# A change to a kernel

A Trainium2 kernel in raw Bass. Each change is traced through the code before it is run; then its result is given, and at the end why.

## The inputs

From the reference program:

~~~python
kernel_name = 'mk_cond_resid_d4_seqx_r2_c4d35f'
~~~

The reference program's inputs, by name, type and shape:

~~~text
x: float32 [16, 512, 512]
cond_1024: float32 [16, 512]
L0_cond_W1: float32 [512, 512]
L0_cond_b1: float32 [512]
L0_cond_W2: float32 [512, 512]
L0_cond_b2: float32 [512]
L1_cond_Wx: float32 [512, 512]
L1_cond_Wh: float32 [512, 512]
L1_cond_b: float32 [512]
L2_cond_W_f: float32 [512, 512]
L2_cond_b_f: float32 [512]
L2_cond_W_i: float32 [512, 512]
L2_cond_b_i: float32 [512]
L2_cond_W_h: float32 [512, 512]
L2_cond_b_h: float32 [512]
L3_cond_base_layer: float32 [512, 512]
L3_cond_w1: float32 [512, 512]
L3_cond_b1: float32 [512]
L3_cond_w2: float32 [512, 8192]
L3_cond_b2: float32 [8192]
L3_cond_ln_g: float32 [512]
L3_cond_ln_b: float32 [512]
~~~

## The kernel

This version passes the check below. Parts that the changes do not touch are left out, as marked.

~~~python
import itertools
from contextlib import ExitStack
import concourse.bass as bass
from concourse import mybir
P = 128
B, T, D = 16, 512, 512
C = D // P
TS = 32
NBLK = T // TS
TOK = B * TS
RANK = 8
PADB = 32
PAIR = 2 * RANK
EPS2 = 1e-8
XT = 5
KINDS = "xfic"
# ... lines 17 to 20 left out
PW = TOK // PIECES
# ... lines 22 to 34 left out
ACT_WORK = {1: [("x2h", 0), ("x2h", 1)], 2: [("x2h", 2), ("x2h", 3)], 3: [("x", 0), ("g", 3)], 4: [("x", 1)], 6: [("x", 2)], 8: [("x", 3)],
            10: [("f", 0)], 12: [("i", 0)], 13: [("x1h", 0)], 14: [("f", 1)], 16: [("i", 1)], 17: [("x1h", 1)], 19: [("g", 0)], 20: [("f", 2)],
            21: [("x1h", 2)], 22: [("i", 2)], 23: [("g", 1)], 25: [("x1h", 3)], 26: [("f", 3)], 28: [("i", 3)], 29: [("g", 2)]}
# ... lines 38 to 40 left out
DVE_LATE = {0: [("r", 3, 7), ("a", 1)], 1: [("n", 2)], 2: [("p", 1, 0)], 3: [("n", 3)], 4: [("p", 1, 1)], 5: [("p", 2, 0)], 6: [("p", 2, 1)],
            7: [("p", 3, 0)], 8: [("p", 3, 1)], 9: [("a", 2), ("a", 3)], 10: [("b", 0)], 11: [("z", 0)], 12: [("x1", 0), ("y", 0)], 13: [("s", 0)], 14: [("r", 0, 1), ("r", 0, 2)],
            15: [("r", 0, 4), ("r", 0, 5)], 16: [("x1", 1), ("r", 0, 7)], 17: [("s", 1)], 18: [("r", 1, 1), ("r", 1, 2)],
            19: [("r", 1, 4), ("r", 1, 5)], 20: [("x1", 2), ("r", 1, 7)], 21: [("n", 0)], 22: [("p", 0, 0)], 23: [("s", 2)],
            24: [("x1", 3), ("r", 2, 1)], 25: [("r", 2, 3), ("r", 2, 4)], 26: [("r", 2, 6), ("r", 2, 7)], 27: [("n", 1)], 28: [("p", 0, 1)],
            29: [("s", 3)], 30: [("r", 3, 1), ("r", 3, 2)], 31: [("r", 3, 4), ("r", 3, 5)]}
AHEAD = 4
JOINED = 5
def moved_up(table, kinds):
    out = {}
    for t, items in table.items():
        for item in items:
            if t < CARRIED:
                out.setdefault(t, []).append((t, item))
            if item[0] not in kinds and t >= CARRIED:
                out.setdefault(t, []).append((t, item))
            elif item[0] in kinds:
                at = (t if t >= CARRIED else t + TS) - AHEAD
                if at < TS:
                    out.setdefault(at, []).append((at + AHEAD, item))
    return out
ACT_LAST = moved_up(ACT_WORK, "fig")
# ... lines 63 to 87 stand in the diff
SUMS = C * 2 * B
def build(nc, a, out):
    with ExitStack() as ctx:
        def sb(name, shape, dt=F32):
            return ctx.enter_context(nc.sbuf_tensor(name, shape, dt))
        def ps(name, shape):
            return ctx.enter_context(nc.psum_tensor(name, shape, F32))
        def sem(name):
            return ctx.enter_context(nc.semaphore(name))
        x2_d, g_d, n_d = (nc.dram_tensor(s, [B, P, C, T], F32, kind="Internal").ap() for s in ("x2_d", "g_d", "n_d"))
        xa_d = nc.dram_tensor("xa_d", [RANK, B, D], F32, kind="Internal").ap()
        xb_d = nc.dram_tensor("xb_d", [B, RANK, D], F32, kind="Internal").ap()
        xs_d = nc.dram_tensor("xs_d", [B, 2, RANK, D], F32, kind="Internal").ap()
        ident = sb("ident", [P, P])
        condT = sb("condT", [P, C, PADB])
        xt = [sb(f"xt{q}", [P, C, TOK]) for q in range(XT)]
        xw = [sb(f"xw{q}", [P, TS, C, B]) for q in range(2)]
        hbuf = sb("hbuf", [P, RING * OCT, C, B])
        whole = sb("wx_hi", [P, C, D], F32R), sb("wx_lo", [P, C, D], F32R)
        with ExitStack() as early:
            x3h0, x3l0, x3h1, x3l1 = (early.enter_context(nc.sbuf_tensor(s, [P, C, TOK], F32R)) for s in ("x3h0", "x3l0", "x3h1", "x3l1"))
        half = {k: (sb(f"w{k}_h", [P, C, D], F16), sb(f"w{k}_l", [P, C, D], F16)) for k in KINDS}
# ... lines 110 to 114 left out
        x1h, x1l = sb("x1h", [P, C, TOK], F16), sb("x1l", [P, C, TOK], F16)
        with ExitStack() as early:
            stage1, stage2 = (early.enter_context(nc.sbuf_tensor(f"stage{e}", [P, C, D], F32)) for e in (1, 2))
        x2h, x2l = sb("x2h", [P, C, TOK], F16), sb("x2l", [P, C, TOK], F16)
# ... lines 119 to 125 left out
        with ExitStack() as early:
            rawi = early.enter_context(nc.sbuf_tensor("rawi", [P, C, D], F32))
# ... lines 128 to 140 left out
        total, inv, sup = sb("total", [P, 7]), sb("inv", [P, C + NBLK]), sb("sup", [P, C + NBLK])
# ... lines 142 to 147 left out
        ae, scale = sb("ae", [B, D]), sb("scale", [B, B])
# ... lines 149 to 156 left out
        z, z3 = aux[:, 0:P], spare[:, 0:P]
# ... lines 158 to 164 left out
        w1T, w2T, w1h, wx, wh = stage1[:], chunked(xw[1]), xt[2][:], xt[4][:], gates[:, 0:C]
        raw = {"x": wx, "f": xt[3][:], "i": rawi[:], "c": xt[4][:]}
# ... lines 167 to 172 left out
        gin = [xt[1][:], late2[:]]
        nin = [chunked(xw[0]), late1[:]]
        xin = [xt[2][:], xt[3][:]]
        x3hi, x3lo = [x3h0, x3h1], [x3l0, x3l1]
        xlast = xt[(NBLK - 1) % XT]
# ... lines 178 to 190 left out
        s_am, s_bd, s_ws, s_up, s_hx, s_tok = (sem("v_" + s) for s in "s_am s_bd s_ws s_up s_hx s_tok".split())
        d_ring, d_lr = [sem(f"p_d_ring{e}") for e in range(3)], [sem(f"p_d_lr{e}") for e in range(2)]
        (s_id, s_one, s_cols, s_colsT, s_z, s_zc, s_v, s_sg, s_turn, s_turned, s_ln, s_ae, s_mx, s_amx, s_wh, s_bc, s_wxh, s_wxl, s_w3h, s_w3l,
         s_hyp, s_lr) = (
            sem("p_" + s) for s in ("s_id s_one s_cols s_colsT s_z s_zc s_v s_sg s_turn s_turned s_ln s_ae s_mx s_amx s_wh s_bc s_wxh s_wxl s_w3h s_w3l "
                                    "s_hyp s_lr").split())
        (s_x1, s_x1h, s_x1l, s_xp, s_xw, s_rec, s_halves, s_pre, s_h, s_hb, s_hs, s_x2, s_x2h, s_x2l, s_lowd, s_f, s_i, s_c, s_fs, s_is, s_gs, s_r, s_fr,
         s_in, s_g, s_n, s_zero, s_car, s_P, s_X) = (
            sem("r_" + s) for s in ("s_x1 s_x1h s_x1l s_xp s_xw s_rec s_halves s_pre s_h s_hb s_hs s_x2 s_x2h s_x2l s_lowd s_f s_i s_c s_fs s_is s_gs s_r s_fr "
# ... lines 200 to 228 left out
        def _(sp):
            def load_x(q, m):
# ... lines 231 to 234 left out
                sp.dma_start(xt[q % XT][:, m, :], a["x"][q, m]).then_inc(d_x[m], 16)
# ... lines 236 to 243 left out
            def spill_X(b, m):
                sp.wait_ge(s_X, C * b + m + 1)
                sp.dma_start(columns(x2_d, b, m), xt[b % XT][:, m, :].rearrange("p (b t) -> p b t", t=TS)).then_inc(d_X[m], 16)
# ... lines 247 to 256 left out
            def gate_weight(n):
# ... lines 258 to 261 left out
                sp.dma_start(raw["fic"[n]], a[("Wf", "Wi", "Wc")[n]]).then_inc((d_f, d_i, d_c)[n], 16)
            def factors_out(g):
                sp.wait_ge(s_lr, g + 1)
                for e in range(C):
                    src, d0 = lr[g % 2][e * PADB:e * PADB + B], (g % 2 * C + e) * (D // RANK)
                    dst = xa_d.rearrange("r b d -> b r d") if g < 2 else xb_d
                    sp.dma_start(dst[:, :, d0:d0 + D // RANK], src).then_inc(d_lr[g % 2], 16)
# ... lines 269 to 279 left out
            gate_weight(0)
            gate_weight(1)
            for m in range(C):
                load_x(2, m)
            unit(2)
            sp.dma_start(c2s[:], a["c2"]).then_inc(d_c2, 16)
            unit(3)
            unit(4)
            unit(5)
            unit(6)
            factors_out(0)
            for u in range(7, 11):
                unit(u)
            gate_weight(2)
            factors_out(1)
            for u in range(11, 15):
                unit(u)
            factors_out(2)
            unit(15)
# ... lines 299 to 308 stand in the diff
                spill_g(b, 3)
                for m in range(1, C):
                    spill_X(b, m)
                    if m > 1 and b + XT < NBLK:
                        load_x(b + XT, m - 1)
                if b + XT < NBLK:
                    load_x(b + XT, C - 1)
            def within(b):
                spill_g(b, 0)
                spill_n(b, 0)
                spill_g(b, 1)
                spill_n(b, 1)
                spill_X(b, 0)
                spill_g(b, 2)
                if b + XT < NBLK:
                    load_x(b + XT, 0)
            for j in range(1, NBLK):
                if j == NBLK - 1:
                    sp.wait_ge(s_xp, C * NBLK)
# ... lines 328 to 434 left out
        def _(pe):
# ... lines 436 to 438 left out
            def step(j, t):
                pe.wait_ge(s_hs, TS * j + t + 1)
                if j == 0 and t == BOUND_FIRST:
                    bound(0, 7, amax[:, 0:7, :], 6 * C)
                elif j == 0 and t == BOUND_C:
                    bound(35, 1, amax[:, 3:4, :], 7 * C)
                elif 0 < j and j + 2 < NBLK and t == BOUND_STEP:
# ... lines 446 to 461 left out
            def group_part(n, lo, hi, j):
                kind, m = GROUPS[n]
                b = j + 1 if kind == "x" else j - 1
                if lo == 0:
                    bank_free(j, n)
                    if kind == "x":
                        pe.wait_ge(s_x1h, C * (b + 1))
                        pe.wait_ge(s_x1l, C * (b + 1))
                    if b == (2 if kind == "x" else 0):
                        pe.wait_ge(s_w3l, C * (KINDS.index(kind) + 1))
                whi, wlo = whole if kind == "x" and b < 2 else half[kind]
                ahi, alo = ((x1hi, x1lo) if b < 2 else (x1h, x1l)) if kind == "x" else (x2h, x2l)
# ... lines 474 to 533 left out
            for e, k in ((0, 0), (0, 1), (1, 0), (1, 1), (0, 2), (0, 3), (1, 2), (1, 3)):
                pe.wait_ge(s_x1h, k + 1)
                pe.wait_ge((s_wxh, s_wxl)[e], k + 1)
                for m in range(C):
                    nc.tensor.matmul(bank[m][:], whole[e][:, k, m * P:(m + 1) * P], x1hi[:, k, :], start=(k == 0 and e == 0), stop=False)
                if (e, k) == (0, 3):
                    pe.wait_ge(s_ae, 1)
                    for c in range(C):
                        last = nc.tensor.matmul(cols[:, c, :], cent[:, c * P:(c + 1) * P], scale[:], start=True, stop=True)
# ... lines 543 to 553 left out
            dense(aeT, w1h, 2, z3)
            pe.wait_ge(s_x1l, C)
# ... lines 556 to 566 left out
            for t in range(TS):
# ... lines 568 to 571 left out
                if t < len(X_COUNT):
                    for e in range(X_CUTS[t], X_CUTS[t + 1]):
                        group_part(e // GM, e % GM, e % GM + 1, 0)
                if t and t < X_FIRST:
                    keep_clock_first(1 if t in UNITS else 4)
                if t in UNITS:
                    factor_piece(UNITS[t])
# ... lines 579 to 601 left out
            def last_high(n):
                kind, m = LAST_GROUPS[n]
                for k in range(C):
                    if n == 0:
                        pe.wait_ge(s_x2h, C * b + k + 1)
                    for e, w in enumerate(half[kind]):
                        nc.tensor.matmul(bank[n % C][:], w[:, k, m * P:(m + 1) * P], x2h[:, k, :], start=(k == 0 and e == 0), stop=False)
# ... lines 609 to 674 left out
        def _(act):
            unscale = act.alloc_register("unscale")
            def tanh(j, t):
                o = (TS * j + t) // OCT
                act.wait_ge(s_pre, TS * j + t + 1)
                nc.scalar.activation(hs[:, :, 0, :], pre[t % 2][:], ACT.Tanh, scale=unscale).then_inc(s_h, 1)
                nc.scalar.activation(hps, pre[t % 2][:], ACT.Tanh, scale=unscale).then_inc(s_h, 1)
                if t % OCT == 0 and o >= RING:
                    act.wait_ge(s_x2, o - RING + 1)
                nc.scalar.activation(hbuf[:, t % (RING * OCT)], pre[t % 2][:], ACT.Tanh, scale=unscale).then_inc(s_hb, 1)
            def x1_high(q, m):
# ... lines 686 to 688 left out
                nc.scalar.copy((x1hi if q < 2 else x1h)[:, m, :], xt[q % XT][:, m, :]).then_inc(s_x1h, 1)
            def input_products(q, m):
                act.wait_ge(s_xp, C * q + m + 1)
                if q >= 2 and m == 0:
                    act.wait_ge(s_bd, known(q) if q > 2 else 8)
                nc.scalar.activation(xw[q % 2][:, :, m, :].rearrange("p t b -> p b t"), bank[m][:].rearrange("p (b t) -> p b t", t=TS),
                                     ACT.Identity, bias=sbx[:, m:m + 1], scale=whs[:, 2:3] if q < 2 else gscale[:, q, 0:1]).then_inc(s_xw, 1)
            def x2_high(b, m):
                act.wait_ge(s_x2, C * (b + 1))
                if b:
                    act.wait_ge(s_c, C * b)
                else:
                    act.wait_ge(s_hyp, C * C)
                    act.wait_ge(s_up, C + m + 1)
                nc.scalar.copy(x2h[:, m, :], xt[b % XT][:, m, :]).then_inc(s_x2h, 1)
            def gate(b, kind, m, n):
                act.wait_ge(made[kind], C * b + m + 1)
                if kind == "f" and m == 0:
                    act.wait_ge(s_bd, known(b) if b > 2 else 8)
                scale = gscale[:, b, KINDS.index(kind):KINDS.index(kind) + 1]
                if C * b + m >= 2 and not (kind == "i" and b == NBLK - 1 and m >= 2):
                    act.wait_ge(s_g if kind == "f" else s_n, C * b + m - 1)
                if kind == "i":
                    nc.scalar.activation(ivalue(b, m), bank[n % C][:], ACT.Sigmoid, bias=bias["i"][:, m:m + 1], scale=scale).then_inc(s_is, 1)
                else:
                    nc.scalar.activation(fbuf[:, m % 2, :], bank[n % C][:], ACT.Sigmoid, bias=bias["f"][:, m:m + 1], scale=scale)
                    act.wait_ge(s_gs, C * b + m) if C * b + m else act.wait_ge(s_lr, C)
                    if b == NBLK - 2 and m == 0:
                        act.wait_ge(s_xal, 1)
                    nc.scalar.activation(fps, bank[n % C][:], ACT.Sigmoid, bias=bias["f"][:, m:m + 1], scale=scale).then_inc(s_fs, 1)
            def forget_share(b, m):
                act.wait_ge(s_fr, C * b + m + 1)
                if b:
                    act.wait_ge(d_g[m], 16 * b)
                    act.wait_ge(s_P, 2 * (C * (b - 1) + m + 1))
# ... lines 724 to 729 stand in the diff
            def base_high(c):
                act.wait_ge(s_b2, c + 1)
                nc.scalar.copy(bhi[:, c, :], braw[:, c, :]).then_inc(s_bh, 1)
            nc.scalar.dma_start(condT[:], a["condT"]).then_inc(d_cond, 16)
            nc.scalar.dma_start(row[:], a["rows"]).then_inc(d_rows, 16)
            nc.scalar.dma_start(crow, a["cond"]).then_inc(d_crow, 16)
            nc.scalar.dma_start(bias6[:], a["bias"]).then_inc(d_bias, 16)
            def wx_high(k):
                act.wait_ge(d_wx[k], 16)
                nc.scalar.copy(whole[0][:, k, :], wx[:, k, :]).then_inc(s_wxh, 1)
            act.wait_ge(s_z, 1)
            nc.scalar.activation(sg[:], z, ACT.Sigmoid).then_inc(s_sg, 1)
            act.wait_ge(s_ln, 2)
            nc.scalar.activation(ae[:], cent[:], ACT.Square, accum_out=stat[:, 1:2]).then_inc(s_ln, 1)
            wx_high(0)
            act.wait_ge(s_z, 2)
            act.wait_ge(s_v, 1)
            nc.scalar.activation(sg[:], z, ACT.Sigmoid).then_inc(s_sg, 1)
            wx_high(1)
            x1_high(0, 0)
            x1_high(0, 1)
            for k in range(2, C):
                wx_high(k)
                x1_high(0, k)
            act.wait_ge(s_ln, 4)
            nc.scalar.activation(stat[:, 3:4], stat[:, 2:3], ACT.Sqrt).then_inc(s_ln, 1)
            act.wait_ge(s_z, 4)
            act.wait_ge(s_turned, 1)
            nc.scalar.activation(hg[:], z3, ACT.Gelu).then_inc(s_sg, 1)
            nc.scalar.activation(warm[:], ident[:, 0:1], ACT.Sigmoid)
            act.wait_ge(s_wh, 7)
            for m in range(C // 2):
                input_products(0, m)
            act.wait_ge(s_wh, 9)
            act.reg_load(unscale, whs[0:1, 3:4].bitcast(I32))
            act.wait_ge(d_bias, 16)
# ... lines 766 to 773 stand in the diff
                        x1_high(1 if kind == "x1h1" else 2, m)
# ... lines 775 to 783 stand in the diff
                                base_high(m)
                        elif kind == "x":
                            if j + 1 < NBLK:
                                input_products(j + 1, m)
                            elif m == 0:
                                act.wait_ge(s_xat, 1)
                                nc.scalar.copy(xa[:, :, :, 0:RANK], xat.rearrange("p c r b -> p c b r")).then_inc(s_xah, 1)
                            elif m == 1:
                                nc.scalar.copy(xa[:, :, :, RANK:PAIR], xat.rearrange("p c r b -> p c b r")).then_inc(s_xal, 1)
                            elif m == 3:
                                act.wait_ge(d_xb, 16)
                                nc.scalar.copy(xbh.bitcast(F32R), xbraw).then_inc(s_xbh, 1)
                        elif kind == "x2h":
                            x2_high(j - 1, m)
                        elif kind == "g":
                            b = (TS * j + at - CARRIED) // TS - 1
                            if b >= 0:
                                forget_share(b, m)
                        else:
# ... lines 803 to 849 left out
            def put_out(b, t):
# ... lines 851 to 855 left out
                nc.scalar.activation(oout[:, t, :], quarter(b, t)[:], ACT.Copy, scale=itok[:, t:t + 1]).then_inc(s_o, 1)
# ... lines 857 to 903 left out
        def _(pool):
            def x1_low(q, m):
                pool.wait_ge(s_x1h, C * q + m + 1)
                if q < 2:
                    nc.gpsimd.tensor_tensor(x1lo[:, m, :], xt[q % XT][:, m, :], x1hi[:, m, :].bitcast(F32), ALU.subtract).then_inc(s_x1l, 1)
                else:
                    nc.gpsimd.tensor_tensor(x1l[:, m, :], xt[q % XT][:, m, :], x1h[:, m, :], ALU.subtract).then_inc(s_x1l, 1)
            def x2_low(b, m):
                pool.wait_ge(s_x2h, C * b + m + 1)
                nc.gpsimd.tensor_tensor(x2l[:, m, :], xt[b % XT][:, m, :], x2h[:, m, :], ALU.subtract).then_inc(s_x2l, 1)
            def add_h(j, s, lo=0, hi=OCT):
                pool.wait_ge(s_hb, TS * j + OCT * s + hi)
                if s == 0:
                    pool.wait_ge(s_x1l, C * (j + 1))
                    if j:
                        pool.wait_ge(s_bd, known(j) if j > 2 else 8)
                        pool.wait_ge(s_up, C)
                xs = xt[j % XT][:].rearrange("p c (b t) -> p c b t", t=TS)[:, :, :, s * OCT + lo:s * OCT + hi]
                r = s % RING * OCT
                if j:
                    steps = hbuf[:, r + lo:r + hi].rearrange("p t c b -> p (t c b)")
                    nc.gpsimd.tensor_scalar(steps, steps, sup[:, C + j:C + j + 1], None, ALU.mult).then_inc(s_hx, 1)
                    pool.wait_ge(s_hx, C * (j - 1) + s + (2 if lo else 1))
                last = nc.gpsimd.tensor_tensor(xs, xs, hbuf[:, r + lo:r + hi].rearrange("p t c b -> p c b t"), ALU.add)
                if hi == OCT:
                    last.then_inc(s_x2, 1)
            def shares(b, m):
                pool.wait_ge(s_r, PIECES * (C * b + m + 1))
                nc.gpsimd.tensor_tensor(ivalue(b, m), ivalue(b, m), rbuf[:, m % 2, :], ALU.mult).then_inc(s_in, 1)
                nc.gpsimd.tensor_tensor(fbuf[:, m % 2, :], fbuf[:, m % 2, :], rbuf[:, m % 2, :], ALU.mult).then_inc(s_fr, 1)
            def add_P(b, m):
                pool.wait_ge(s_P, 2 * (C * b + m + 1))
                pool.wait_ge(*((s_x2l, C * (b + 1)) if b + 1 < NBLK else (s_lowd, C)))
                xs = xt[b % XT][:, m, :].rearrange("p (b t) -> p b t", t=TS)
                nc.gpsimd.tensor_tensor(xs, xs, pout[:, m, :, 1:SEG], ALU.add).then_inc(s_X, 1)
            def weight_low(n):
                k = KINDS[n // C]
                pool.wait_ge(s_w3h, n + 1)
                nc.gpsimd.tensor_tensor(half[k][1][:, n % C, :], raw[k][:, n % C, :], half[k][0][:, n % C, :], ALU.subtract).then_inc(s_w3l, 1)
            nc.gpsimd.memset(ident[:], 0.0).then_inc(s_id, 1)
            nc.gpsimd.memset(ones[:], 1.0).then_inc(s_one, 1)
            pool.wait_ge(s_id, 1)
            nc.gpsimd.affine_select(out=ident[:], in_=ident[:], compare_op=ALU.not_equal, fill=1.0, base=0,
                                    pattern=[[-1, P]], channel_multiplier=1).then_inc(s_id, 1)
            for c in range(C):
                pool.wait_ge(s_wxh, c + 1)
                nc.gpsimd.tensor_tensor(whole[1][:, c, :], wx[:, c, :], whole[0][:, c, :].bitcast(F32), ALU.subtract).then_inc(s_wxl, 1)
            for m in range(C):
                x1_low(0, m)
            for m in range(C):
# ... lines 954 to 974 stand in the diff
                def low(m):
                    if j + 2 < NBLK:
                        x1_low(j + 2, m)
# ... lines 978 to 983 stand in the diff
                low(1)
                shares(j - 1, 1)
                low(2)
                add_h(j, 2)
                low(3)
                shares(j - 1, 2)
                add_P(j - 1, 0)
                add_h(j, 3)
            def base_low(m):
                pool.wait_ge(s_bh, m + 1)
                nc.gpsimd.tensor_tensor(blo[:, m, :], braw[:, m, :], bhi[:, m, :].bitcast(F32), ALU.subtract).then_inc(s_bl, 1)
            j = NBLK - 1
            add_h(j, 0)
            pool.wait_ge(s_xbh, 1)
            nc.gpsimd.tensor_tensor(xbl.bitcast(F32R), xbraw, xbh, ALU.subtract).then_inc(s_xbl, 1)
            shares(j - 1, 0)
            base_low(0)
            add_h(j, 1)
            shares(j - 1, 1)
# ... lines 1003 to 1011 left out
            def times_n(k):
# ... lines 1013 to 1015 left out
                nc.gpsimd.tensor_tensor(nin[b % 2][:, m, :], nin[b % 2][:, m, :], scan[k % 4], ALU.mult).then_inc(s_u, 1)
# ... lines 1017 to 1027 left out
            def info_share(m):
                pool.wait_ge(s_cb, m + 1)
                pool.wait_ge(s_in, C * last + m + 1)
                nc.gpsimd.tensor_tensor(nst[:, m % 2, :], nst[:, m % 2, :], ibuf[:, m % 2, :], ALU.mult).then_inc(s_n, 1)
# ... lines 1032 to 1070 left out
        def _(dve):
            def x1_gated(q, m):
                dve.wait_ge(d_x[m], 16 * (q + 1))
                if q >= 2 and m == 0:
                    dve.wait_ge(s_bd, known(q) - 3 if q > 2 else 5)
                xs = xt[q % XT][:, m, :].rearrange("p (b t) -> p b t", t=TS)
                gate = gate2 if q < 2 else gate2s
                nc.vector.tensor_tensor(xs, xs, gate[:, m, :].unsqueeze(2).to_broadcast([P, B, TS]), ALU.mult).then_inc(s_x1, 1)
            def greatest(src, to):
                nc.vector.tensor_reduce(to, src, axis=AX.X, op=ALU.max, apply_absolute_value=True).then_inc(s_am, 1)
            def greatest_x(q, m):
                if q < 2:
                    dve.wait_ge(s_x1, C * q + m + 1)
                else:
                    dve.wait_ge(d_x[m], 16 * (q + 1))
                n = C + q if q <= 2 else 7 + q % 2
                greatest(xt[q % XT][:, m, :], amax[:, n, m:m + 1])
            def greatest_weight(n, m):
                if KINDS[n] != "x":
                    dve.wait_ge(d_raw[KINDS[n]], 16)
                greatest(raw[KINDS[n]][:, m, :], amax[:, n, m:m + 1])
            def summed(g, at, n):
                nc.vector.tensor_reduce(total[:, 0:n], bounds[:, at:at + 5 * n].rearrange("p (n e) -> p n e", e=5), axis=AX.X, op=ALU.add).then_inc(s_bd, 1)
            def powers(g, lo, hi):
                part = total[:, 0:hi - lo]
                dve.wait_ge(s_bd, 8 * g + 1)
                nc.vector.tensor_scalar(part.bitcast(I32), part.bitcast(I32), 0x7F800000, None, ALU.bitwise_and).then_inc(s_bd, 1)
                dve.wait_ge(s_bd, 8 * g + 2)
                nc.vector.tensor_scalar(inv[:, lo:hi], part, LOW, TOP, ALU.mult, ALU.min).then_inc(s_bd, 1)
                dve.wait_ge(s_bd, 8 * g + 3)
                nc.vector.tensor_scalar(sup[:, lo:hi].bitcast(I32), inv[:, lo:hi].bitcast(I32), -1, 254 << 23, ALU.mult, ALU.add).then_inc(s_bd, 1)
                dve.wait_ge(s_bd, 8 * g + 4)
            def scaled_gate(q):
                nc.vector.tensor_scalar(gate2s, gate2, sup[:, C + q:C + q + 1], None, ALU.mult).then_inc(s_bd, 1)
            def outer(to, by_kind, by_block):
                shape = [P, 3, C]
                nc.vector.tensor_tensor(to, by_kind.unsqueeze(1).to_broadcast(shape), by_block.unsqueeze(2).to_broadcast(shape), ALU.mult).then_inc(s_bd, 1)
            def first_scales():
                nc.vector.tensor_scalar(inv[:, 0:1], inv[:, 0:1], whs[:, 2:3], None, ALU.mult).then_inc(s_bd, 1)
                dve.wait_ge(s_bd, 6)
                outer(gscale[:, 0:3, :], inv[:, 0:C], inv[:, C:C + 3])
                nc.vector.tensor_tensor(ratio[:, 1:3], inv[:, C:C + 2], sup[:, C + 1:C + 3], ALU.mult).then_inc(s_bd, 1)
            def info_scales():
                powers(1, C - 1, C)
                nc.vector.tensor_scalar(cwide[:], bias["c"], sup[:, C - 1:C], None, ALU.mult).then_inc(s_bd, 1)
                dve.wait_ge(s_bd, 13)
                outer(cbias[:, 0:3, :], cwide[:], sup[:, C:C + 3])
                nc.vector.tensor_copy(ratio[:, 0:1], sup[:, C:C + 1]).then_inc(s_bd, 2)
            def block_scales(q):
# ... lines 1120 to 1137 stand in the diff
                if C * b + m >= 2:
                    dve.wait_ge(s_in, C * b + m - 1)
                    dve.wait_ge(s_fr, C * b + m - 1)
                nc.vector.scalar_tensor_tensor(rbuf[:, m % 2, :], fps, EPS2, ivalue(b, m), ALU.add, ALU.add).then_inc(s_gs, 1)
            def recip(b, m, e, n=1):
                if e == 0:
                    dve.wait_ge(s_gs, C * b + m + 1)
                piece = rbuf[:, m % 2, e * PW:(e + n) * PW]
                nc.vector.reciprocal(piece, piece).then_inc(s_r, n)
            def new_info(b, m, n):
                dve.wait_ge(s_c, C * b + m + 1)
                dve.wait_ge(s_in, C * b + m + 1)
                if 2 * b + m // 2:
                    dve.wait_ge(d_n[m % 2], 16 * (2 * b + m // 2))
                if b == NBLK - 1 and m >= 2:
                    dve.wait_ge(s_nc, 2 * m - 2)
                if m == 0:
                    dve.wait_ge(s_bd, known(b))
                nc.vector.scalar_tensor_tensor(nst[:, m % 2, :], bank[n % C][:], cbias[:, b, m:m + 1], ivalue(b, m),
                                               ALU.add, ALU.mult).then_inc(s_n, 1)
            def carry(b, m, h):
# ... lines 1159 to 1162 left out
                if m == 0 and h == 0:
                    dve.wait_ge(s_bd, known(b))
                nc.vector.tensor_scalar(pz.rearrange("p (b t) -> p b t", t=SEG)[:, :, 0], src, ratio[:, b:b + 1], None, ALU.mult).then_inc(s_car, 1)
            def decay(b, m, h):
# ... lines 1167 to 1172 left out
                nc.vector.tensor_tensor_scan(dst, src, pz, 0.0, ALU.mult, ALU.add).then_inc(s_P, 1)
            def seed(j, t):
                j, t = j + t // TS, t % TS
                if j == NBLK:
                    return
                if t == 0 and j:
                    dve.wait_ge(s_xw, C * (j + 1))
                gate = xw[j % 2][:, t].unsqueeze(2).to_broadcast([P, C, 2, B])
                keep = halves.unsqueeze(1).unsqueeze(3).to_broadcast([P, C, 2, B])
                nc.vector.tensor_tensor(sums[t % 2], gate, keep, ALU.mult)
            def work(j, t, item):
                kind, m = item[0], item[1]
                b = (TS * j + t - CARRIED) // TS - 1
                if kind == "x1":
                    if j + 2 < NBLK:
                        x1_gated(j + 2, m)
                    elif j + 1 == NBLK:
                        if m == 0:
                            dve.wait_ge(d_base, 16)
                        at = slice(m * P, (m + 1) * P)
# ... lines 1193 to 1199 stand in the diff
                    if q < NBLK:
                        if kind == "zr":
                            summed(q - 1, 30 + 5 * j + 5, 1)
                        elif kind == "z":
                            powers(q - 1, C + q, C + q + 1)
                            scaled_gate(q)
                        else:
                            block_scales(q)
                elif b >= 0:
                    if kind == "s":
                        gate_sum(b, m)
                    elif kind == "r":
                        recip(b, m, item[2])
                    elif kind == "n":
                        new_info(b, m, GROUPS.index(("c", m)))
                    elif kind == "k":
                        carry(b, m, item[2])
                    else:
                        decay(b, m, item[2])
            def factors(g):
# ... lines 1220 to 1222 left out
                    dve.wait_ge(d_lr[g % 2], 16 * C)
                nc.vector.tensor_tensor(lr[g % 2], lrp[g % 2][:].rearrange("p (d r) -> p r d", r=RANK),
                                        c2s[:, g, :].rearrange("p (d r) -> p r d", r=RANK), ALU.add).then_inc(s_lr, 1)
            def first_work(item):
                if item[0] == "x11":
                    x1_gated(1, item[1])
                elif item[0] == "x1":
                    x1_gated(2, item[1])
                elif item[0] == "l":
                    factors(item[1])
                elif item[0] == "aw":
                    greatest_weight(item[1], item[2])
                elif item[0] == "ax":
                    greatest_x(item[1], item[2])
                elif item[0] == "zr":
                    summed(item[1], 35 * item[1], 1 if item[1] else 7)
                elif item[0] == "z1":
                    powers(0, 0, 7)
                    scaled_gate(2)
                elif item[0] == "z2":
# ... lines 1243 to 1252 stand in the diff
            nc.vector.memset(hs[:], 0.0).then_inc(s_hs, 1)
            nc.vector.memset(aeT[:], 0.0)
            nc.vector.memset(three[:], 3.0)
            nc.vector.memset(amax[:, C - 1, 0:C], 0.0)
            nc.vector.memset(amax[:, 0:C, 4], WMIN)
            nc.vector.memset(amax[:, C:, 4], XMIN)
            dve.wait_ge(d_crow, 16)
            nc.vector.tensor_reduce(stat[:, 0:1], crow, axis=AX.X, op=ALU.add).then_inc(s_ln, 1)
            dve.wait_ge(s_sg, 1)
            nc.vector.tensor_tensor(hg[:], z, sg[:], ALU.mult).then_inc(s_v, 1)
            dve.wait_ge(s_ln, 1)
            nc.vector.scalar_tensor_tensor(cent[:], stat[:, 0:1].to_broadcast([B, D]), -1.0 / D, crow, ALU.mult, ALU.add).then_inc(s_ln, 1)
            dve.wait_ge(s_turn, 1)
            nc.vector.tensor_copy(hT[:].rearrange("p c b -> p (c b)"), turned).then_inc(s_turned, 1)
            dve.wait_ge(s_ln, 3)
            nc.vector.tensor_scalar(stat[:, 2:3], stat[:, 1:2], 1.0 / D, LN_EPS, ALU.mult, ALU.add).then_inc(s_ln, 1)
            dve.wait_ge(s_turn, 2)
            nc.vector.tensor_scalar(gate2, by_batch, 2.0, None, ALU.add).then_inc(s_turned, 1)
            dve.wait_ge(s_turned, 2)
            for m in range(C):
                x1_gated(0, m)
            for m in range(C):
                greatest_x(0, m)
# ... lines 1276 to 1278 left out
            nc.vector.tensor_scalar(scale[:], ident[0:B, 0:B], stat[:, 0:1], None, ALU.mult).then_inc(s_ae, 1)
# ... lines 1280 to 1283 left out
            nc.vector.tensor_tensor(aeT[:, :, 0:B], cols, gain, ALU.mult).then_inc(s_colsT, 1)
# ... lines 1285 to 1293 left out
            nc.vector.tensor_scalar(whr[:, 3:4], whr[:, 0:1], 2.0 ** -14, None, ALU.mult)
            nc.vector.tensor_scalar(whr[:, 1:2].bitcast(I32), whr[:, 0:1].bitcast(I32), -1, 254 << 23, ALU.mult, ALU.add).then_inc(s_wh, 1)
            dve.wait_ge(s_wh, 4)
            nc.vector.tensor_scalar(whr[:, 2:3], whr[:, 1:2], 2.0 ** 14, None, ALU.mult).then_inc(s_wh, 1)
# ... lines 1298 to 1301 left out
            nc.vector.tensor_scalar(sbx, sbx, whs[:, 2:3], None, ALU.mult).then_inc(s_wh, 1)
            dve.wait_ge(s_wh, 7)
            nc.vector.tensor_scalar(wh_hi, wh, whs[:, 2:3], None, ALU.mult).then_inc(s_wh, 1)
# ... lines 1305 to 1307 left out
            nc.vector.scalar_tensor_tensor(wh_lo, wh, whs[:, 2:3], wh_hi, ALU.mult, ALU.subtract).then_inc(s_wh, 1)
            dve.wait_ge(s_turn, 3)
            nc.vector.tensor_scalar(h0wh[:], by_batch, whs[:, 2:3], None, ALU.mult).then_inc(s_turned, 1)
            for m in range(C // 2, C):
                dve.wait_ge(s_xp, m + 1)
                nc.vector.tensor_scalar(xw[0][:, :, m, :].rearrange("p t b -> p b t"), bank[m][:].rearrange("p (b t) -> p b t", t=TS),
                                        whs[:, 2:3], sbx[:, m:m + 1], ALU.mult, ALU.add).then_inc(s_xw, 1)
            dve.wait_ge(s_xw, C)
            dve.wait_ge(s_turned, 3)
            for j in range(NBLK):
                for t in range(TS):
# ... lines 1319 to 1326 left out
                        nc.vector.tensor_reduce(pre[t % 2][:], sums[t % 2].rearrange("p c a b -> p c b a"), axis=AX.X, op=ALU.add).then_inc(s_pre, 1)
                    seed(j, t + 1)
                    if j == 0:
                        for item in DVE_FIRST_EARLY.get(t, []):
                            first_work(item)
                    elif j + 1 == NBLK:
                        for at, item in DVE_EARLY_LAST.get(t, []):
                            work(j, at, item)
                    else:
                        for item in DVE_EARLY.get(t, []):
                            work(j, t, item)
                    dve.wait_ge(s_h, 2 * (TS * j + t) + 2)
                    nc.vector.tensor_tensor(hs[:, :, 1, :], hps, hs[:, :, 0, :], ALU.subtract).then_inc(s_hs, 1)
                    if j == 0:
                        for item in DVE_FIRST_LATE.get(t, []):
                            first_work(item)
                    elif j + 1 == NBLK:
                        for at, item in DVE_LATE_LAST.get(t, []):
                            work(j, at, item)
# ... lines 1346 to 1359 stand in the diff
                            nc.vector.tensor_copy(itok[part, :], inv[part, C:].rearrange("p (t e) -> p t e", e=C)[:, :, e]).then_inc(s_tok, 1)
                    if j == 1 and t == 10:
                        nc.vector.memset(pz, 0.0).then_inc(s_zero, 1)
                        for e in range(2):
                            dve.wait_ge(d_lr[e], 16 * C * 2)
                        nc.vector.memset(gst[:, :, :, 0], 0.0).then_inc(s_zero, 1)
            def suffix(k):
                b, m = k // C, k % C
                loaded(dve, "g", k)
                if k >= 4:
                    dve.wait_ge(s_u, k - 3)
                elif k == 0:
                    dve.wait_ge(s_one2, 2)
                    dve.wait_ge(s_rec, TS * NBLK)
                nc.vector.tensor_tensor_scan(scan[k % 4][:, ::-1], gin[b % 2][:, m, ::-1], konst[:, 1:2].to_broadcast([P, T]), inv[:, C - 1:C],
                                             ALU.mult, ALU.mult).then_inc(s_S, 1)
            def hidden(k):
                b, m = k // C, k % C
                dve.wait_ge(s_u, k + 1)
# ... lines 1379 to 1381 left out
                nc.vector.tensor_tensor_scan(total, konst[:], nin[b % 2][:, m, :], 0.0, ALU.mult, ALU.add).then_inc(s_H, 1)
# ... lines 1383 to 1397 left out
            for m in range(C):
                dve.wait_ge(s_x2h, C * last + m + 1)
                nc.vector.tensor_tensor(x2l[:, m, :], xlast[:, m, :], x2h[:, m, :], ALU.subtract).then_inc(s_lowd, 1)
# ... lines 1401 to 1438 left out
            for t in (1, 3):
                dve.wait_ge(s_op, NT * (B - 1) + t + 1)
                dve.wait_ge(d_out[t], 16 * (B - 1))
                nc.vector.tensor_scalar(oout[:, t, :], quarter(B - 1, t)[:], itok[:, t:t + 1], None, ALU.mult).then_inc(s_ol, 1)
# ... lines 1443 to 1446 left out
def kernel(**inputs):
# ... lines 1448 to 1472 left out
    for name, view in laid.items():
# ... lines 1474 to 1480 left out
~~~

## The check

Each version is built for the chip and then run in the instruction-level simulator with its race detector on. The run must end, and the outputs must be finite and agree with the reference within bounds. A version can fail by a data race, a semaphore race, a deadlock, NaN or inf, wrong values, a read of memory that it has not written, or a refusal by the build. The simulator fills memory that was never written with NaN and refuses most reads of bytes that still belong to an earlier tile.

## Change 1, to the kernel above

~~~diff
--- before.py
+++ after.py
@@ -63,25 +63,25 @@
 DVE_EARLY_LAST, DVE_LATE_LAST = (moved_up(t, ("x1", "s", "r", "n", "p", "k")) for t in (DVE_EARLY, DVE_LATE))
 UNITS = {3 + (9 * u + 4) // 5: u for u in range(4 * C)}
 X_FIRST = 6
-X_COUNT = [0 if t < X_FIRST else (5 if t not in UNITS else 1 if t in (9, 11, 14) else 0) for t in range(25)]
+X_COUNT = [0 if t < X_FIRST or t in UNITS else 5 if t in (6, 10, 15, 19) else 4 for t in range(30)]
 X_CUTS = list(itertools.accumulate(X_COUNT, initial=0))
 X_DONE = [next(t for t in range(len(X_COUNT)) if X_CUTS[t + 1] >= GM * (m + 1)) for m in range(C)]
-ACT_FIRST = {}
-for _step, _item in ([(2 + m, ("x1h1", m)) for m in range(C)] + [(X_DONE[m] + 2, ("x", m)) for m in range(C)]
-                     + [((16, 18, 18, 19)[n], ("w", n)) for n in range(C)] + [((19, 20, 20, 22)[n], ("w", C + n)) for n in range(C)]
-                     + [((22, 23, 23, 24)[n], ("w", 2 * C + n)) for n in range(C)] + [((24, 25, 25, 27)[m], ("x1h", m)) for m in range(C)]
-                     + [((30, 31, 31, 31)[n], ("w", 3 * C + n)) for n in range(C)]):
-    ACT_FIRST.setdefault(_step, []).append(_item)
-BOUND_FIRST, BOUND_C, BOUND_STEP = 15, 29, 11
+ACT_FIRST = {2: [("x1h1", 0)], 3: [("x1h1", 1)], 4: [("x1h1", 2)], 5: [("x1h1", 3)], 12: [("x", 0)],
+             17: [("u", 0), ("w", 0)], 18: [("u", 1), ("w", 1)], 19: [("x", 1), ("u", 2)], 20: [("w", 2), ("x1h", 0)], 21: [("u", 3), ("w", 3)],
+             22: [("x1h", 1), ("x1h", 2)], 23: [("x1h", 3), ("u", 4)], 24: [("x", 2), ("w", 4)], 25: [("u", 5), ("w", 5)], 26: [("u", 6), ("w", 6)],
+             27: [("u", 7), ("w", 7)], 28: [("up1", 0), ("up1", 1)], 29: [("up1", 2), ("up1", 3)], 30: [("x", 3), ("u", 8)], 31: [("w", 8), ("u", 9)]}
+ACT_SECOND = {0: [("w", 9), ("u", 10)], 1: [("up0", 0), ("x2h", 0)], 2: [("up0", 1), ("x2h", 1)], 3: [("x", 0), ("up0", 2)], 4: [("x", 1), ("x2h", 2)],
+              5: [("up0", 3), ("x2h", 3)], 6: [("x", 2), ("w", 10)], 7: [("u", 11), ("w", 11)], 8: [("x", 3), ("u", 12)], 9: [("w", 12), ("u", 13)],
+              10: [("f", 0)], 11: [("w", 13), ("u", 14)], 12: [("i", 0), ("w", 14)], 13: [("u", 15), ("w", 15)], 14: [("f", 1)], 15: [("x1h", 0)]}
+ACT_SECOND.update({t: items for t, items in ACT_WORK.items() if t > 15})
+BOUND_FIRST, BOUND_C, BOUND_STEP = 15, 30, 11
 DVE_FIRST_EARLY = {BOUND_FIRST: [("zr", 0)], BOUND_C: [("zr", 1)]}
 DVE_FIRST_LATE = {1: [("x11", 0), ("aw", 0, 0)], 2: [("hgT",), ("x11", 1)], 3: [("x11", 2), ("aw", 0, 1)], 4: [("x11", 3), ("aw", 0, 2)],
                   5: [("aw", 0, 3), ("aw", 1, 0)], 6: [("aw", 1, 1), ("aw", 1, 2)], 7: [("aw", 1, 3), ("aw", 2, 0)],
-                  8: [("aw", 2, 1), ("aw", 2, 2)], 9: [("aw", 2, 3), ("ax", 1, 0)], 10: [("ax", 1, 1), ("ax", 1, 2)], 11: [("ax", 1, 3)],
-                  12: [("ax", 2, 0), ("ax", 2, 1)], 13: [("ax", 2, 2), ("ax", 2, 3)], 15: [("z1",)], 16: [("z2",), ("ws", 0), ("ws", 1)],
-                  17: [("ws", 2), ("ws", 3), ("x1", 0)], 18: [("ws", 4), ("ws", 5)], 19: [("ws", 6), ("x1", 1)],
-                  20: [("ws", 7), ("ws", 8), ("ws", 9)], 21: [("x1", 2), ("ws", 10)], 22: [("ws", 11), ("up1", 0), ("up1", 1)],
-                  23: [("up1", 2), ("up1", 3)], 24: [("x1", 3)], 25: [("aw", 3, 0)], 26: [("aw", 3, 1), ("aw", 3, 2)], 27: [("aw", 3, 3)],
-                  29: [("z3",)], 30: [("ws", 12), ("ws", 13), ("ws", 14)], 31: [("ws", 15)]}
+                  8: [("aw", 2, 1), ("aw", 2, 2)], 9: [("aw", 2, 3), ("ax", 1, 0)], 10: [("ax", 1, 1), ("ax", 1, 2)],
+                  12: [("ax", 1, 3), ("ax", 2, 0)], 13: [("ax", 2, 1), ("ax", 2, 2)], 14: [("ax", 2, 3)], 15: [("z1",)], 16: [("z2",)],
+                  17: [("x1", 0)], 19: [("x1", 1)], 20: [("x1", 2)], 21: [("x1", 3)], 27: [("aw", 3, 0), ("aw", 3, 1)],
+                  28: [("aw", 3, 2), ("aw", 3, 3)], 30: [("z3",)]}
 for _g in range(C - 1):
     DVE_FIRST_LATE.setdefault(5 + (9 * (C * _g + C - 1) + 4) // 5, []).append(("l", _g))
 SLOTS = B * C
@@ -299,10 +299,10 @@
             sp.wait_ge(s_w3l, C * 2)
             for m in range(C):
                 load_x(3, m)
+            factors_out(3)
             sp.wait_ge(s_w3l, C * 4)
             for m in range(C):
                 load_x(4, m)
-            factors_out(3)
             def leftovers(b):
                 spill_n(b, 2)
                 spill_n(b, 3)
@@ -724,6 +724,19 @@
                 else:
                     act.wait_ge(s_zero, 2)
                 nc.scalar.activation(gst[:, m, :, 1:SEG], fbuf[:, m % 2, :].rearrange("p (b t) -> p b t", t=TS), ACT.Copy, bias=EPS2).then_inc(s_g, 1)
+            def weight_up(n):
+                k, m = n // C, n % C
+                if n == 0:
+                    act.wait_ge(s_wxl, C)
+                act.wait_ge(s_bd, 4 if k + 1 < len(KINDS) else 12)
+                piece = raw[KINDS[k]][:, m, :]
+                nc.scalar.activation(piece, piece, ACT.Copy, scale=sup[:, k:k + 1]).then_inc(s_ws, 1)
+            def block_up(q, m):
+                if q:
+                    act.wait_ge(s_x1l, 2 * C)
+                else:
+                    act.wait_ge(s_x2, C)
+                nc.scalar.activation(xt[q][:, m, :], xt[q][:, m, :], ACT.Copy, scale=sup[:, C + q:C + q + 1]).then_inc(s_up, 1)
             def weight_high(n):
                 act.wait_ge(s_ws, n + 1)
                 nc.scalar.copy(half[KINDS[n // C]][0][:, n % C, :], raw[KINDS[n // C]][:, n % C, :]).then_inc(s_w3h, 1)
@@ -766,8 +779,12 @@
             for t in range(TS):
                 tanh(0, t)
                 for kind, m in ACT_FIRST.get(t, []):
-                    if kind == "w":
+                    if kind == "u":
+                        weight_up(m)
+                    elif kind == "w":
                         weight_high(m)
+                    elif kind == "up1":
+                        block_up(1, m)
                     elif kind == "x":
                         input_products(1, m)
                     else:
@@ -775,9 +792,15 @@
             for j in range(1, NBLK):
                 for t in range(TS):
                     tanh(j, t)
-                    plan = [(t, item) for item in ACT_WORK.get(t, [])] if j + 1 < NBLK else ACT_LAST.get(t, [])
+                    plan = [(t, item) for item in (ACT_SECOND if j == 1 else ACT_WORK).get(t, [])] if j + 1 < NBLK else ACT_LAST.get(t, [])
                     for at, (kind, m) in plan:
-                        if kind == "x1h":
+                        if kind == "u":
+                            weight_up(m)
+                        elif kind == "w":
+                            weight_high(m)
+                        elif kind == "up0":
+                            block_up(0, m)
+                        elif kind == "x1h":
                             if j + 2 < NBLK:
                                 x1_high(j + 2, m)
                             elif j + 1 == NBLK:
@@ -954,21 +977,22 @@
                 x1_low(1, m)
             add_h(0, 0)
             add_h(0, 1)
-            for n in range(2 * C):
+            for n in range(C):
                 weight_low(n)
+            for m in range(C):
+                x1_low(2, m)
             add_h(0, 2)
-            for n in range(2 * C, 3 * C):
+            for n in range(C, 2 * C + 2):
                 weight_low(n)
-            for m in range(C):
-                x1_low(2, m)
             add_h(0, 3)
-            for n in range(3 * C, 4 * C):
-                weight_low(n)
             for j in range(1, NBLK):
                 if j >= 2:
                     shares(j - 2, 3)
                 for m in range(C):
                     x2_low(j - 1, m)
+                if j == 1:
+                    for n in range(2 * C + 2, 3 * C + 1):
+                        weight_low(n)
                 if j >= 2:
                     for m in range(1, C):
                         add_P(j - 2, m)
@@ -978,6 +1002,9 @@
                 if j + 1 == NBLK:
                     break
                 add_h(j, 0)
+                if j == 1:
+                    for n in range(3 * C + 1, 4 * C):
+                        weight_low(n)
                 low(0)
                 add_h(j, 1)
                 shares(j - 1, 0)
@@ -1120,18 +1147,6 @@
                 nc.vector.tensor_scalar(gscale[:, q, :], inv[:, 0:C], inv[:, C + q:C + q + 1], None, ALU.mult).then_inc(s_bd, 1)
                 nc.vector.tensor_scalar(cbias[:, q, :], cwide[:], sup[:, C + q:C + q + 1], None, ALU.mult).then_inc(s_bd, 1)
                 nc.vector.tensor_tensor(ratio[:, q:q + 1], inv[:, C + q - 1:C + q], sup[:, C + q:C + q + 1], ALU.mult).then_inc(s_bd, 1)
-            def weight_up(n):
-                k, m = n // C, n % C
-                if n == 0:
-                    dve.wait_ge(s_wxl, C)
-                piece = raw[KINDS[k]][:, m, :]
-                nc.vector.tensor_scalar(piece, piece, sup[:, k:k + 1], None, ALU.mult).then_inc(s_ws, 1)
-            def block_up(q, m):
-                if q:
-                    dve.wait_ge(s_x1l, 2 * C)
-                else:
-                    dve.wait_ge(s_x2, C)
-                nc.vector.tensor_scalar(xt[q][:, m, :], xt[q][:, m, :], sup[:, C + q:C + q + 1], None, ALU.mult).then_inc(s_up, 1)
             def gate_sum(b, m):
                 dve.wait_ge(s_fs, C * b + m + 1)
                 dve.wait_ge(s_is, C * b + m + 1)
@@ -1193,7 +1208,7 @@
                         nc.vector.scalar_tensor_tensor(braw[:, m, at], ident[:], 2.0, braw[:, m, at], ALU.mult, ALU.add).then_inc(s_b2, 1)
                 elif kind in ("a", "b"):
                     q = j + (2 if kind == "a" else 3)
-                    if q < NBLK and (q, m) != (3, 1):
+                    if q < NBLK and (q, m) not in ((3, 1), (4, 0)):
                         greatest_x(q, m)
                 elif kind in ("zr", "z", "y"):
                     q = j + 2
@@ -1243,10 +1258,6 @@
                     first_scales()
                 elif item[0] == "z3":
                     info_scales()
-                elif item[0] == "ws":
-                    weight_up(item[1])
-                elif item[0] == "up1":
-                    block_up(1, item[1])
                 else:
                     dve.wait_ge(s_turn, 4)
                     nc.vector.tensor_copy(hgT[:].rearrange("p c b -> p (c b)"), z).then_inc(s_turned, 1)
@@ -1346,14 +1357,13 @@
                     else:
                         for item in DVE_LATE.get(t, []):
                             work(j, t, item)
-                    if j == 1 and t == 1:
-                        for m in range(C):
-                            block_up(0, m)
                     if j == 1 and t == 2:
                         factors(C - 1)
                     if j == 1 and t == 8:
                         for m in range(2):
                             greatest_x(3, m)
+                    if j == 2 and t == 1:
+                        greatest_x(4, 0)
                     if j == NBLK - 2 and t == 9:
                         for e in range(C):
                             part = slice(e * PADB, (e + 1) * PADB)
~~~

### Trace

1. Hunks in order.
 - Tables: X_COUNT covers 30 steps. ACT_FIRST is rewritten and ACT_SECOND added. BOUND_C goes 29→30. DVE_FIRST_LATE loses "ws" and "up1" and shifts "ax", "aw", "x1", "z3".
 - SP: `factors_out(3)` moves before `sp.wait_ge(s_w3l, C * 4)`.
 - ACT gains `weight_up` and `block_up` (raw[], xt[0], xt[1]; s_ws, s_up) and their dispatch.
 - Pool: the `weight_low` calls are spread into j=1, and `x1_low(2, m)` comes earlier.
 - DVE loses both functions and `block_up(0, m)` at j=1; `greatest_x(4, 0)` moves to j=2, t=1.

2. Does X_COUNT still sum to all products? UNITS gives steps 3,5,7,9,11,12,14,16,18,20,21,23,25,27,29,30. The old table has 9 free steps ×5 = 45, plus one each at 9, 11, 14: 48, so GM = 12. The new free steps are 6,8,10,13,15,17,19,22,24,26,28. Four of 5 and seven of 4 make 48. The running sums are 5,9,14,18,23,27,32,36,40,44,48, so groups end at 10, 17, 22, 28. ACT reads them at 12, 19, 24, 30, each after its producer.

3. Bound counts. By DVE step 14: `greatest_x(0)` 4, "aw" 0..2 12, "ax" 1 and 2 8, total 24 = `6 * C`. The last is issued after step 14's hs, and step 15 of PE can get it. "aw" 3 at 27 and 28 gives 28 = `7 * C` before step 30. "zr" and "z3" sit at 30. For q=3 the four calls fall at j=1, t=8 and 9 (36). For q=4 they fall at j=2, t=0, 1, 9, 9 (40). The threshold lines of the j≥1 bound are left out; 36 and 40 are the complete counts.

4. Do the scales exist when ACT reads them? `powers(0, 0, 7)` writes sup as the fourth s_bd increment; `weight_up` waits for 4. For kind c, `powers(1, C - 1, C)` starts after 8, with summed 9, then 10, 11, sup 12: `... else 12`. Block scales sup[C] and sup[C+1] belong to the first call, already waited for by `weight_up(0)` at step 17. These waits cover the reads.

5. In-place scaling of raw and xt. DVE's absolute-max reads precede s_bd = 4 (or 12) through s_am, PE and `summed`. Pool's reads of wx are met by `act.wait_ge(s_wxl, C)`, and xt[1] by `act.wait_ge(s_x1l, 2 * C)`. `weight_high(n)` waits `s_ws, n + 1`, which the same queue has issued: u4 at 23/w4 at 24, u9 at 31/w9 at (1,0), u10 at (1,0)/w10 at (1,6), u15 and w15 at (1,13). `ACT.Copy` with a [P,1] scale is already used in `put_out`; the Trainium skill's ScalarE page allows a per-partition pointer scale. The factors are powers of two, so the values do not change.

6. s_up. up1 makes 1..4, up0 makes 5..8. `x2_high(0, m)` waits `C + m + 1`; up0 m stands before x2h m at t = 1, 2, 3/4 and 5. `add_h(1, ..)` waits `s_up, C`. All increments come from ACT alone.

7. Cycle through Pool? Pool runs add_h(0,1), low 0..3 (w3 at 21), x1_low(2) (x1h at 20, 22, 22, 23), add_h(0,2), low 4..9 (w9 at (1,0)), add_h(0,3). up0 at (1,1) waits `s_x2, C`, and w9 is earlier on ACT. With RING = 2, tanh at (1,0) needs s_x2 3 and (1,8) needs 4: both available. Then x2_low(0) (x2h through t=5), low 10..12 (w12 at t=9), add_h(1,0), low 13..15 (w15 at t=13). tanh(1,16) needs s_x2 5 and is after t=9; tanh(1,24) needs 6, with x1h 0 at t=15. No cycle. RING is not printed; a ring of 1 would block tanh(1,8), but `s % RING` points to more.

8. SP cycle? DVE at (1,10) waits `d_lr[e], 16 * C * 2`, which needs `factors_out(3)`. Left behind `s_w3l` 16 it would wait on w15 at (1,13), a real cycle. The move puts it behind `s_w3l, C * 2` only, met by low 7 (w7 at 27). `factors(C - 1)` runs at (1,2). This closes the loop.
 - `load_x(4)` follows w15, and the first DVE wait on it is now j=2, t=0 and 1, because `(4, 0)` is excluded from "b" at (1,10).

9. gate_weight(2) refills xt[4], shared by raw x and raw c. Its wait lines are left out. If it waits for low 0..3, w3 at 21 serves before unit(11) is needed by PE at 23. DVE's "aw" 3 starts at 27.

10. Does `x1_high(2, m)` at 20..23 block on the block-1 products, which end at PE step 28? Lines 686 to 688 are left out. A guard on s_xp reaching 8 for q = 2 would be a cycle, but x1h has no reader before block 2 (`x1hi if q < 2 else x1h`). The printed lines need no such guard.

11. PE's waits: f for b=0 needs s_w3l 8, i needs 12 (w11 at t=7), c needs 16 (w15 at t=13). ACT takes f at t=10 and i at 12, while DVE takes c first at 21, so the i and c groups can start after their weights. The group steps are left out.

12. Removed ordering. Previously low 8..11 preceded add_h(0,3), so s_x2 = 4 covered Pool's reads of rawi. Now low 10 and 11 follow it. rawi lies in an `early` stack, so later tensors take its bytes. Any tensor written after an i product is covered by `group_part`'s wait for 12. fbuf at (1,10) follows f, where that wait is only for 8, and `memset(pz, 0.0)` at (1,10) shows no wait. Whether fbuf or pz sits on rawi is in lines left out, so no overlap can be charged.

13. ACT_SECOND omits ("g", 3) at t=3; for j=1 that item has b = -1 and did nothing. x at 3, 4, 6, 8, f at 10 and 14, i at 12 and the items after 15 are retained.

14. Weighing: no fault follows from the printed lines. The riskiest new access is Pool's late read of rawi beside writes to reused bytes; for i-dependent buffers the line `pe.wait_ge(s_w3l, C * (KINDS.index(kind) + 1))` closes it. For fbuf and pz the layout is unseen, which leaves a data race as the main residual risk. The forecast is a pass.

Verdict before the run: it passes the check (chance of passing: 66 in 100).

### Result

The version passed the check. It also gave the right result on a Trainium2 chip.

## Why change 1 passed

A near version deadlocked:

~~~text
DeadlockException: Deadlock detected!
simulate(): machine quiescent with 76 timeline(s) still parked — deadlock:
  core 0 I-143: parked on SemWait { wait: SyncWait { sync_type: semaphore, id: 146, ant_name: Some("p_s_w3l"), wait_mode: sem_ge_imm, wait_value: Some(16), wait_reg: None }, receive_overhead_ns: 0 }
  core 0 I-23696: parked on SemWait { wait: SyncWait { sync_type: semaphore, id: 156, ant_name: Some("r_s_pre"), wait_mode: sem_ge_imm, wait_value: Some(44), wait_reg: None }, receive_overhead_ns: 8 }
[cut]
~~~

From that version to this one:

~~~diff
--- before.py
+++ after.py
@@ -300,8 +300,8 @@
             for m in range(C):
                 load_x(3, m)
+            factors_out(3)
             sp.wait_ge(s_w3l, C * 4)
             for m in range(C):
                 load_x(4, m)
-            factors_out(3)
             def leftovers(b):
                 spill_n(b, 2)
~~~

The tightest place is a ring through SP, DVE, ACT and Pool. The change moves `weight_high(15)` to `13: [("u", 15), ("w", 15)]` of block 1, so `s_w3l` cannot reach 16 before ACT has passed tanh(1,13). At block 1, t == 10, DVE runs `dve.wait_ge(d_lr[e], 16 * C * 2)`, that is 128. Each `factors_out` call adds 64 to its semaphore, so `d_lr[1]` needs groups 1 and 3.

In the near version `factors_out(3)` stood after `sp.wait_ge(s_w3l, C * 4)`. The message fits both ends: one timeline is parked on `p_s_w3l` >= 16, most likely SP's wait, though PE's wait before the c group of block 0 has the same value, and one on `r_s_pre` >= 44. Since 44 = 32 + 11 + 1, the latter is ACT's tanh(1,11). That DVE sits at its `d_lr` wait is likely; the printed part does not name it.

Placing `factors_out(3)` behind only `sp.wait_ge(s_w3l, C * 2)` breaks the ring: low 7 needs `("w", 7)` at step 27 of block 0. Before the change the later position was safe, because `("w", 15)` ran at step 31 of block 0 and Pool finished all `weight_low` calls before its block loop. The rule, from code and message: an in-order queue must not hold a transfer behind a wait that needs that transfer's consumer.

The trace in hindsight. The forecast was right, and step 8 decided it: it names the cycle that the near version then showed. Step 3 is false in its last totals: by the printed calls, the four for q=3 raise 28 to 32 and the four for q=4 raise it to 36, so 36 and 40 are not the complete counts. Step 7's remark that "a ring of 1 would block tanh(1,8)" is true but does not name the first block. With RING = 1, tanh(1,0) would already block, since it needs `s_x2` 4, add_h(0,3) follows low 9, and w9 is issued after tanh(1,0). The other counts recompute.

Steps 3, 9, 10 and 11 met left-out lines. Step 5's powers of two rest on an unprinted `LOW`, step 7 on an unprinted `RING`, step 13 on an unprinted `CARRIED`. The result settles that no hidden guard in steps 9 and 10 closes a cycle, and that the simulator's detector found no race on the rawi bytes of step 12; the chip run gave right values.

To carry over. When work that raises a semaphore moves to a later step, list every queue that waits for its final value, and check whether anything queued behind that wait is needed by an engine at an earlier step than the moved work.
